# A change to a kernel

A Trainium2 kernel in raw Bass. Each change is traced through the code before it is run; then its result is given, and at the end why.

## The inputs

From the reference program:

~~~python
kernel_name = 'mk_conv_preact_d2_conv_nhwc128_r4_c935c3'
~~~

The reference program's inputs, by name, type and shape:

~~~text
x: float32 [16, 32, 32, 32]
L0_conv_ln_w: float32 [32]
L0_conv_ln_b: float32 [32]
L0_conv_Wq: float32 [32, 128]
L0_conv_Wk: float32 [32, 128]
L0_conv_Wv: float32 [32, 128]
L0_conv_Wg: float32 [32, 128]
L0_conv_bg: float32 [128]
L0_conv_Wo: float32 [128, 32]
L0_conv_bo: float32 [32]
L1_conv_alpha_in: float32 [1]
L1_conv_beta_in: float32 [1]
L1_conv_W_la: float32 [32, 32]
L1_conv_b_la: float32 [32]
L1_conv_W_ga: float32 [32, 32]
L1_conv_b_ga: float32 [32]
L1_conv_W_lb: float32 [32, 32]
L1_conv_b_lb: float32 [32]
L1_conv_W_gb: float32 [32, 32]
L1_conv_b_gb: float32 [32]
L1_conv_alpha_o: float32 [1]
L1_conv_beta_o: float32 [1]
L1_conv_W_go: float32 [32, 32]
L1_conv_b_go: float32 [32]
L1_conv_W_lo: float32 [32, 32]
L1_conv_b_lo: float32 [32]
~~~

## The kernel

This version passes the check below. Parts that the changes do not touch are left out, as marked.

~~~python
import concourse.bass as bass
from concourse import mybir
from contextlib import ExitStack
f32 = mybir.dt.float32
f16 = mybir.dt.float16
bf16 = mybir.dt.bfloat16
ACT = mybir.ActivationFunctionType
ALU = mybir.AluOpType
AX = mybir.AxisListType
N, L, D, H, C = 16, 32, 32, 8, 16
A2, A4 = 4, 8
SB = 4
NS = L // SB
QS = SB * A4
COLS = QS * N
HP = H // 2
EPS = 1e-5
HI, LO = 0, 1
def build(nc, x, ln_w, ln_b, Wq, Wk, Wv, Wg, bg, Wo, bo, al_in, be_in, W_la, b_la, W_ga, b_ga,
          W_lb, b_lb, W_gb, b_gb, al_o, be_o, W_go, b_go, W_lo, b_lo, out):
    ctx = ExitStack()
    with ctx:
        def sb(name, shape, dt=f32):
            return ctx.enter_context(nc.sbuf_tensor(name, shape, dt))
        sem_names = {}
        def sem(name):
            s = ctx.enter_context(nc.semaphore(name))
            sem_names[name] = s
            return s
# ... lines 30 to 37 left out
        Z = sb("Z", [128, 2, A4, 2, A2, D, SB], f16)
        t_sb = sb("t_sb", [128, 2, QS, H, N], f16)
        S_sb = sb("S_sb", [128, QS, A2, N])
        PP = sb("PP", [128, 2, QS, 128], f16)
        P2 = PP[:, 0].rearrange("p q (k m) -> p q k m", k=2)
        PT = PP[:, 1]
# ... lines 44 to 46 left out
        sums = sb("sums", [128, QS * A2])
# ... lines 48 to 79 left out
        ln_inv = sb("ln_inv", [128, A2 * SB])
        ln_mu = sb("ln_mu", [128, 2, A2 * SB])
        ln_var = sb("ln_var", [128, 2, A2 * SB])
        ln_ve = sb("ln_ve", [128, 2, A2 * SB])
        ln_rs = sb("ln_rs", [128, 2, A2 * SB])
        st1 = sb("st1", [128, 2, NS, N])
        w1_in = sb("w1_in", [128, A2, D])
        w2_in = sb("w2_in", [64, A2, D])
        w12_f = sb("w12_f", [128, 192])
        W1_bd = sb("W1_bd", [128, 2, 2, 2, D, A2], f16)
        Wgo_bd = sb("Wgo_bd", [128, 2, A2, D], f16)
        Wlo_bd = sb("Wlo_bd", [128, A2, D])
        b1_in = sb("b1_in", [128, 2, 2, D])
        b1_r = sb("b1_r", [128, 2, 2, 2, D])
        b1_s = sb("b1_s", [128, 3, 2, 2, D], bf16)
        B1 = sb("B1", [128, 2, 2, D, A2], bf16)
        ones_bf = sb("ones_bf", [128, 128], bf16)
        ones_col = sb("ones_col", [128, 1])
        col = sb("col", [128, 17])
# ... lines 99 to 101 left out
        (Bgo, Blo, Ain, Bin, Aout, Bout, V, RV, KR, KS, KT, CV, T0, BGH, RW, BOH, BLH) = range(17)
        gn_sq = th[:, :, :, :].rearrange("p k h c -> p (k h c)").rearrange("p (e m) -> p e m", e=A2)
        gn_x = [S_sb[:, 16 * k:16 * k + 16].rearrange("p q a n -> p (q a n)") for k in (0, 1)]
        z1 = [t_sb[:, k].rearrange("p q h i -> p (q h i)").rearrange("p (a n b) -> p a n b", a=A4, n=N)
              for k in (HI, LO)]
        z1f = [v.rearrange("p (f n b) -> p f n b", f=A4, n=4)
               for v in (zc[:, :, :, :, :].rearrange("p k a b d -> p (k a b d)"), sq[:, :])]
        a_buf = [u_sb[:, 2 * k:2 * k + 2].rearrange("p h q i -> p (h q i)")
                 .rearrange("p (c i) -> p c i", c=D) for k in (0, 1)]
        b_buf = [u_sb[:, 4 + 2 * k:6 + 2 * k].rearrange("p h q i -> p (h q i)")
                 .rearrange("p (c i) -> p c i", c=D) for k in (0, 1)]
        x_perm = u_sb[:, :, :, :].rearrange("p h q i -> p (h q i)").rearrange("p (b e d) -> p b e d", b=L, e=A2)
        bbd = [PP[:, :, :, :].rearrange("p k q m -> p (k q m)").bitcast(f32)
               .rearrange("p (n c j) -> p n c j", n=4, j=L), x_tok[:, :, :, :].rearrange("p a b c -> p (a b c)").rearrange("p (n c j) -> p n c j", n=4, j=L)]
        gt = [S_sb[:, 4 * k:4 * k + 4].rearrange("p q a n -> p (q a n)")
              .rearrange("p (m c a) -> p m (c a)", a=A2, m=2) for k in range(3)]
        x1_nfb = xT[:, :].rearrange("p (b f n) -> p b n f", f=A4, n=N)
        k_sb = og[:, :, :].rearrange("p h c -> p (h c)")
        kT = th[:, :, :, :].rearrange("p k h c -> p (k h c)")
        tg = Z[:, :, :, :, :, :, :].rearrange("p r f k e d b -> p (r f k e d b)").bitcast(f32)
        x2 = tg[:, 4096:8192]
        tg = tg[:, 0:4096]
        pair_n = lambda v, u: v[:, :, 2 * u:2 * u + 2]
        unit4 = lambda v, u: pair_n(v.rearrange("p (b n f) -> p b n f", n=N, f=A4), u)
        unit = lambda v, u: unit4(v, u).rearrange("p b n f -> p b (n f)")
# ... lines 127 to 131 left out
        zn_dram = nc.dram_tensor("zn_dram", [N, A4, NS, 2, A2, D * SB], f16, kind="Internal").ap()
        k_dram = nc.dram_tensor("k_dram", [D, A4, A2, N * L], f32, kind="Internal").ap()
        PS = [ctx.enter_context(nc.psum_tensor(f"PS{i}", [128, 512], f32)) for i in range(8)]
# ... lines 135 to 193 left out
        x1_sq = sem("x1_sq")
        x1_st = sem("x1_st")
        g2_ok = sem("g2_ok")
        g2_mm = sem("g2_mm")
        bbd_z = sem("bbd_z")
        z1_m = [sem("z1_m0"), sem("z1_m1")]
        z1_h = sem("z1_h")
        z1_l = [sem("z1_l0"), sem("z1_l1")]
        pj_mm = sem("pj_mm")
        pj_th = sem("pj_th")
        pj_ok = sem("pj_ok")
        bbd_ld = [sem("bbd_ld0"), sem("bbd_ld1")]
        k_mm = sem("k_mm")
        k_cp = sem("k_cp")
        k_sq = sem("k_sq")
        k_st = [sem("k_st0"), sem("k_st1")]
        kT_ld = [sem(f"kT_ld{g}") for g in range(4)]
        go_mm = sem("go_mm")
        go_th = sem("go_th")
# ... lines 213 to 221 left out
        LZ, LV = 7, 4
        LOOPS = (NS - 4) // 2
        UNITS = (0, 2, 4, 1, 3, 5, 6, 7)
        POOL_UNITS = (0, 2, 1, 3)
        NZ_MASKS, NZ_Z = 15, 3
        WTS, WTS2 = 16 * 9, 16 * 16
        def bcast(ap, axis, n):
            v = ap.unsqueeze(axis)
            return v.to_broadcast([n if i == axis else s for i, s in enumerate(v.shape)])
        edb = lambda z: z.rearrange("p e b d -> p e d b")
        def wait_zn(engine, j):
            if j == 0:
                engine.wait_ge(ln_0, LZ)
            else:
                engine.wait_ge(ln_z, LZ * j)
# ... lines 237 to 239 left out
        def sp_store(sp, j, par):
            wait_zn(sp, j)
            sp.dma_start(zn_dram.rearrange("n f s k e m -> (n f) s (k e m)")[:, bass.ds(j, 1)],
                         zn_tok[:, par].rearrange("p k e d b -> p (k e d b)").unsqueeze(1)).then_inc(zn_st[par], 16)
        def sp_period(sp, j, par, half, last=False):
            sp.wait_ge(zT_ok, j + 1)
            if j == 1:
                sp.wait_ge(s_mm, 4)
            for e in range(A2):
                rows = slice(D * e, D * e + D)
                sp.dma_start(zbd[rows, e], znT[rows]).then_inc(zbd_ld, 16)
            if not last:
                sp_store(sp, j + 1, 1 - par)
# ... lines 253 to 261 left out
        def k_store(engine, g):
            engine.wait_ge(k_cp, 2 * g + 2)
            src = k_sb.rearrange("p (s c m) -> p s c m", s=2, c=8)[:, g % 2]
            dst = k_dram[:, :, :, 128 * g:128 * g + 128]
            engine.dma_start(dst.rearrange("(c8 c4) f e m -> c4 (f e) c8 m", c4=4)
                             .rearrange("c4 i c8 m -> (c4 i) c8 m"), src).then_inc(k_st[g % 2], 16)
        def k_load(engine, g):
            engine.wait_ge(k_st[g % 2], 16 * (g // 2 + 1))
            for e in range(A2):
                engine.dma_start(kT.rearrange("p (f m) -> p f m", f=A4)[D * e:D * e + D, :, 128 * g:128 * g + 128],
                                 k_dram[:, :, e, 128 * g:128 * g + 128]).then_inc(kT_ld[g], 16)
# ... lines 273 to 306 left out
            def bbd_load(g):
                sp.wait_ge(pj_ok, 16 * (g + 1))
                if g == 0:
                    sp.wait_ge(bbd_z, 2)
                if g >= 2:
                    sp.wait_ge(k_mm, 2 * (g - 1))
                for n in range(4):
                    rows = slice(L * n, L * n + L)
                    sp.dma_start(bbd[g % 2][rows, n].rearrange("p c j -> p (c j)"),
                                 b_buf[g % 2][rows].rearrange("p c j -> p (c j)")).then_inc(bbd_ld[g % 2], 16)
# ... lines 317 to 334 left out
        def pool_ln_front(pool, j, par):
            z = zc[:, par].rearrange("p e b d -> p e (b d)").rearrange("p e (b d) -> p e b d", d=D)
            if j >= 2:
                wait_zn(pool, j - 2)
            nc.gpsimd.tensor_tensor(z, x_tok[:, :, bass.ds(j * SB, SB), :],
                                    bcast(bcast(gn_r[:, :], 1, SB), 1, A2), ALU.mult).then_inc(ln_z, 1)
            pool.wait_ge(ln_z, LZ * (j - 1) + 1)
            zf = zc[:, par].rearrange("p e b d -> p (e b) d")
            nc.gpsimd.tensor_tensor(zf, zf, bcast(gn_sh[:, :], 1, A2 * SB), ALU.add).then_inc(ln_z, 1)
        def pool_ln_back(pool, j, par):
            zf = zc[:, par].rearrange("p e b d -> p (e b) d")
            pool.wait_ge(ln_v, LV * (j + 1))
            nc.gpsimd.tensor_tensor(ln_rs[:, par], ln_ve[:, par], minus_half[:, 0:A2 * SB], ALU.pow).then_inc(ln_z, 1)
            pool.wait_ge(ln_z, LZ * (j - 1) + 3)
            nc.gpsimd.tensor_tensor(zf, zf, bcast(ln_rs[:, par], 2, D), ALU.mult).then_inc(ln_z, 1)
            pool.wait_ge(ln_z, LZ * (j - 1) + 4)
            nc.gpsimd.tensor_tensor(zf, zf, bcast(w_bc[:, :], 1, A2 * SB), ALU.mult).then_inc(ln_z, 1)
            pool.wait_ge(ln_z, LZ * (j - 1) + 5)
            nc.gpsimd.tensor_tensor(zf, zf, bcast(b_bc[:, :], 1, A2 * SB), ALU.add).then_inc(ln_z, 1)
        def pool_ln_low(pool, j, par):
            pool.wait_ge(ln_a, j + 1)
            nc.gpsimd.tensor_tensor(zn_tok[:, par, LO], edb(zc[:, par]), zn_tok[:, par, HI], ALU.subtract).then_inc(ln_z, 1)
        def pool_norm(pool, m, ks):
            pool.wait_ge(p_rec, 2 * m + ks[0] // 2 + 1)
            for k in ks:
                P = S_sb[:, 8 * k:8 * k + 8].rearrange("p q a n -> p (q a) n")
                nc.gpsimd.tensor_tensor(P, P, bcast(rden[:, 32 * k:32 * k + 32], 2, N), ALU.mult).then_inc(p_nrm, 1)
        def p_low(engine, ops, m, ks):
            for k in ks:
                P = S_sb[:, 8 * k:8 * k + 8].rearrange("p q a n -> p q (a n)")
                engine.wait_ge(p_hi, 4 * m + k + 1)
                ops.tensor_tensor(P2[:, 8 * k:8 * k + 8, LO], P, P2[:, 8 * k:8 * k + 8, HI],
                                  ALU.subtract).then_inc(p_lo, 1)
        def pool_sqx(pool, s):
            pool.wait_ge(x1_ok, s + 1)
            v = xT[:, bass.ds(s * COLS, COLS)]
            nc.gpsimd.tensor_tensor(sqx[:, :], v, v, ALU.mult).then_inc(x1_sq, 1)
        def pool_period(pool, j, par, tail=True, LN=True, stats=True):
            if LN and not (j == 0):
                pool_ln_front(pool, j + 1, 1 - par)
# ... lines 375 to 389 left out
        def z1_norm(engine, ops, g, done):
            for n in range(4 * g, 4 * g + 4):
                ops.tensor_scalar(z1f[g % 2][:, :, n % 4], xT[:, :].rearrange("p (b f n) -> p f b n", f=A4, n=N)[:, :, :, n],
                                  g2[:, 10, n:n + 1], g2[:, 11, n:n + 1], ALU.mult, ALU.add).then_inc(done, 1)
        def z1_low(engine, ops, g, done):
            halves = 2 if g == 0 else 1
            for k in range(halves):
                fs = slice(A4 // halves * k, A4 // halves * (k + 1))
                engine.wait_ge(z1_h, g + k + 1 + (g > 0))
                ops.tensor_tensor(z1[LO][:, fs, 4 * g:4 * g + 4], z1f[g % 2][:, fs], z1[HI][:, fs, 4 * g:4 * g + 4],
                                  ALU.subtract).then_inc(done, 1)
        def pool_clear2():
            zeros = lambda v: nc.gpsimd.memset(v, 0.0)
            zeros(B1[:, :, :, :, :].rearrange("p k m d e -> p (k m d e)").bitcast(f32))
            zeros(W1_bd[:, :, :, :, :, :].rearrange("p l k m d e -> p (l k m d e)").bitcast(f32))
            zeros(Wgo_bd[:, :, :, :].rearrange("p l e d -> p (l e d)").bitcast(f32))
            zeros(Wlo_bd[:, :, :].rearrange("p e d -> p (e d)"))
            nc.gpsimd.memset(ones_bf[:, :], 1.0)
            nc.gpsimd.memset(ones_col[:, :], 1.0)
            nc.gpsimd.memset(allsum[:, 0], 1.0 / (A2 * N * D))
            nc.gpsimd.memset(allsum[:, 1], 1.0 / (N * L * L * D)).then_inc(zeros_w2, 1)
        @block.gpsimd
        def _(pool):
            nc.gpsimd.memset(minus_half[:, :], -0.5).then_inc(zeros_z, 1)
# ... lines 414 to 458 left out
            nc.gpsimd.memset(bbd[0].rearrange("p n c j -> p (n c j)"), 0.0).then_inc(bbd_z, 1)
            pool.wait_ge(g2_ok, 15)
            z1_norm(pool, nc.gpsimd, 1, z1_m[1])
            pool.wait_ge(z1_l[0], 2)
            z1_norm(pool, nc.gpsimd, 2, z1_m[1])
            pool.wait_ge(z1_l[0], 3)
            z1_norm(pool, nc.gpsimd, 3, z1_m[1])
            z1_low(pool, nc.gpsimd, 2, z1_l[1])
            z1_low(pool, nc.gpsimd, 3, z1_l[1])
            pool.wait_ge(k_ok, 4)
            nc.gpsimd.tensor_tensor(col[:, KR:KR + 1], col[:, RV:RV + 1], minus_half[:, 0:1], ALU.pow).then_inc(rsq_k, 1)
            for u in POOL_UNITS:
                pool.wait_ge(lo_g, UNITS.index(u) + 1)
                nc.gpsimd.tensor_tensor(unit4(x2, u), unit4(x2, u), pair_n(x1_nfb, u), ALU.add).then_inc(x2_ok[0], 1)
        def act_ln_square(act, j, par):
            act.wait_ge(ln_v, LV * j + 2)
            nc.scalar.activation(sq[:, 0:512], zc[:, par].rearrange("p e b d -> p (e b d)"),
                                 ACT.Square).then_inc(ln_q, 1)
        def act_ln_high(act, j, par, half):
            if j == 0:
                act.wait_ge(ln_0, 6)
            else:
                act.wait_ge(ln_z, LZ * (j - 1) + 6)
            if j >= 2:
                act.wait_ge(zn_st[par], 16 * half)
            nc.scalar.copy(zn_tok[:, par, HI], edb(zc[:, par])).then_inc(ln_a, 1)
        def act_znT(act, j):
            if j == 1:
                act.wait_ge(zbd_ld, 64)
            act.wait_ge(zT_mm, j + 1)
            src = bank_w[:, :].bitcast(f16).rearrange("p (k n f) -> p k f n", f=A4, n=N)
            dst = znT[:, :, :].rearrange("p k c -> p (k c)").rearrange("p (k f n) -> p k f n", f=A4, n=N)
            nc.scalar.copy(dst, src).then_inc(zT_ok, 1)
        def act_weights(act):
            for r in range(2):
                nc.scalar.copy(Wv_p[:, r::2, r], wv_in[:, r::2]).then_inc(wprep_a, 1)
            act.wait_ge(wT_mm, 4)
            nc.scalar.mul(w12_f[:, 64:128], PS[6][:, 64:128], 0.5)
            nc.scalar.copy(w12_f[:, 0:64], PS[6][:, 0:64])
            nc.scalar.copy(w12_f[:, 128:192], PS[6][:, 128:192]).then_inc(wprep_a, 1)
# ... lines 499 to 501 left out
            def u_copies(ks):
                for k in ks:
                    act.wait_ge(u_mm, 8 * s + k + 1)
                    nc.scalar.copy(u_sb[:, :, 4 * k:4 * k + 4].rearrange("p h q i -> p q h i"),
                                   bank_u(k)[:, :].rearrange("p (q h i) -> p q h i", q=4, h=H)).then_inc(u_ok, 1)
            def p_high(ks):
                for k in ks:
                    act.wait_ge(p_nrm, 4 * m + k + 1)
                    if m >= 1:
                        act.wait_ge(pt_mm, 4 * (m - 1) + k + 1)
                    nc.scalar.copy(P2[:, 8 * k:8 * k + 8, HI],
                                   S_sb[:, 8 * k:8 * k + 8].rearrange("p q a n -> p q (a n)")).then_inc(p_hi, 1)
            def t_high(hs):
                for h in hs:
                    act.wait_ge(t_mm, H * j + h + 1)
                    nc.scalar.copy(t_sb[:, HI, :, h], bank_tg(h)[:, :].rearrange("p (q i) -> p q i", i=N)).then_inc(t_hi, 1)
            def exps(ks):
                for k in ks:
                    act.wait_ge(s_sub, 4 * j + k + 1)
                    v = S_sb[:, 8 * k:8 * k + 8].rearrange("p q a n -> p (q a n)")
                    nc.scalar.activation(v, v, ACT.Exp).then_inc(s_exp, 1)
            def gates(ks):
                for k in ks:
                    act.wait_ge(g_mm, HP * j + k + 1)
                    nc.scalar.activation(th[:, par, k], bank_tg(H + k)[:, :], ACT.Tanh, bias=bg_h[:, :],
                                         scale=0.5).then_inc(g_th, 1)
            def PT_copy(k):
                act.wait_ge(pt_mm, 4 * s + k + 1)
                nc.scalar.copy(PT[:, 8 * k:8 * k + 8].rearrange("p q m -> p (q m)"),
                               bank_b(k)[:, :].bitcast(f16)).then_inc(pt_ok[1], 1)
# ... lines 532 to 583 left out
        def _(act):
# ... lines 585 to 591 left out
            def xT_copy(i):
                act.wait_ge(xT_mm, i + 1)
                nc.scalar.copy(xT[:, COLS * i:COLS * i + COLS].rearrange("p (b f n) -> p b f n", f=A4, n=N),
                               PS[2 + i % 2][:, :].rearrange("p (b n f) -> p b f n", f=A4, n=N)).then_inc(xT_ok, 1)
# ... lines 596 to 629 left out
            nc.scalar.activation(sqx[:, :], xT[:, (NS - 1) * COLS:], ACT.Square).then_inc(x1_sq, 1)
            act.wait_ge(g2_ok, 12)
            nc.scalar.activation(g2[:, 6], g2[:, 5], ACT.Sqrt).then_inc(rsq, 1)
            nc.scalar.activation(scrap[:, 0:1], minus_half[:, 0:1], ACT.Tanh)
            def z1_high(g):
                if g == 0:
                    act.wait_ge(z1_m[0], 4)
                else:
                    act.wait_ge(z1_m[1], 4 * g)
                halves = 2 if g == 0 else 1
                for k in range(halves):
                    fs = slice(A4 // halves * k, A4 // halves * (k + 1))
                    nc.scalar.copy(z1[HI][:, fs, 4 * g:4 * g + 4], z1f[g % 2][:, fs]).then_inc(z1_h, 1)
            z1_high(0)
            def gates(g):
                for f in range(A4):
                    if A4 * g + f in (2, 6, 13):
                        z1_high((2, 6, 13).index(A4 * g + f) + 1)
                    i = A4 * g + f
                    act.wait_ge(pj_mm, i + 1)
                    if i >= 3:
                        act.wait_ge(pj_ok, 2 * (i - 2))
                    nc.scalar.activation(gt[i % 3].rearrange("p m x -> p (m x)"), PS[i % 3][:, 0:256],
                                         ACT.Tanh, scale=0.5).then_inc(pj_th, 1)
            def k_copies(g):
                if g == 0:
                    act.wait_ge(z1_l[1], 2)
                for h in range(2):
                    i = 2 * g + h
                    act.wait_ge(k_mm, i + 1)
                    if g >= 2:
                        act.wait_ge(k_st[g % 2], 16)
                    dst = k_sb.rearrange("p (s c m) -> p s c m", s=2, c=8)[:, g % 2, 4 * h:4 * h + 4]
                    nc.scalar.activation(dst.rearrange("p c m -> p (c m)"), PS[3 + i % 4][:, :], ACT.Identity,
                                         accum_out=ksum[:, 0, i:i + 1]).then_inc(k_cp, 1)
                    nc.scalar.activation(sq[:, 512 * h:512 * h + 512], PS[3 + i % 4][:, :], ACT.Square,
                                         accum_out=ksum[:, 1, i:i + 1]).then_inc(k_sq, 1)
# ... lines 667 to 672 left out
            k_copies(2)
            act.wait_ge(g2_ok, 9)
            def out_gates(js):
                for j in js:
                    act.wait_ge(go_mm, j + 1)
                    nc.scalar.activation(unit4(tg, j), unit_ps(PS[j % 3]), ACT.Tanh,
                                         bias=col[:, BGH:BGH + 1], scale=0.5).then_inc(go_th, 1)
            out_gates(range(0, 6))
            k_copies(3)
            out_gates((6, 7))
            act.wait_ge(k_ok, 8)
            for u in UNITS:
                act.wait_ge(lo_mm, UNITS.index(u) + 1)
                nc.scalar.activation(unit4(x2, u), unit_ps(bank_lo(u)), ACT.Identity, bias=col[:, CV:CV + 1], scale=col[:, KS:KS + 1]).then_inc(lo_s, 1)
            for i in range(0, NS, 2):
                act.wait_ge(x2_mm, i + 1)
                nc.scalar.copy(out_tok[:, :, SB * i:SB * i + SB].rearrange("p e b d -> p b e d"),
                               PS[1 + i % 3][:, :].rearrange("p (b e d) -> p b e d", b=SB, e=A2)).then_inc(x2_cp[0], 1)
        def dve_ln_centre(dve, j, par):
            z = zc[:, par].rearrange("p e b d -> p (e b) d")
            if j == 0:
                dve.wait_ge(ln_0, 2)
            else:
                dve.wait_ge(ln_z, LZ * (j - 1) + 2)
            nc.vector.tensor_reduce(ln_mu[:, par], z, op=ALU.add, axis=AX.X).then_inc(ln_v, 1)
            dve.wait_ge(ln_v, LV * j + 1)
            nc.vector.scalar_tensor_tensor(out=z, in0=bcast(ln_mu[:, par], 2, D), scalar=-1.0 / D, in1=z,
                                           op0=ALU.mult, op1=ALU.add).then_inc(ln_v, 1)
        def dve_ln_rstd(dve, j, par):
            dve.wait_ge(ln_q, j + 1)
            nc.vector.tensor_reduce(ln_var[:, par], sq[:, 0:512].rearrange("p (t d) -> p t d", d=D), op=ALU.add,
                                    axis=AX.X).then_inc(ln_v, 1)
            dve.wait_ge(ln_v, LV * j + 3)
            nc.vector.tensor_scalar(ln_ve[:, par], ln_var[:, par], 1.0 / D, EPS, ALU.mult, ALU.add).then_inc(ln_v, 1)
        def dve_sums(dve, m, ks):
            for k in ks:
                dve.wait_ge(s_exp, 4 * m + k + 1)
                nc.vector.tensor_reduce(sums[:, 32 * k:32 * k + 32], S_sb[:, 8 * k:8 * k + 8]
                                        .rearrange("p q a n -> p (q a) n"), op=ALU.add, axis=AX.X).then_inc(p_sum, 1)
        def dve_stats(dve, s):
            dve.wait_ge(x1_ok, s + 1)
            nc.vector.tensor_reduce(st1[:, 0, bass.ds(s, 1)].rearrange("p s n -> p (s n)"),
                                    xT[:, bass.ds(s * COLS, COLS)].rearrange("p (q n) -> p n q", n=N),
                                    op=ALU.add, axis=AX.X).then_inc(x1_st, 1)
            dve.wait_ge(x1_sq, s + 1)
            nc.vector.tensor_reduce(st1[:, 1, bass.ds(s, 1)].rearrange("p s n -> p (s n)"),
                                    sqx[:, :].rearrange("p (q n) -> p n q", n=N),
                                    op=ALU.add, axis=AX.X).then_inc(x1_st, 1)
        def dve_reciprocal(dve, m, half):
            dve.wait_ge(p_sum, 4 * m + 2 * half + 2)
            if m >= 1:
                dve.wait_ge(p_nrm, 4 * m)
            nc.vector.reciprocal(rden[:, 64 * half:64 * half + 64], sums[:, 64 * half:64 * half + 64]).then_inc(p_rec, 1)
        def dve_gate_weights(dve):
            dve.wait_ge(wprep_a, 6)
            nc.vector.tensor_tensor(Wg_s[:, LO], wg_in[:, :, :].rearrange("p h c -> p (h c)"), Wg_s[:, HI],
                                    ALU.subtract).then_inc(wprep, 1)
        def dve_period(dve, j, par, tail=True, B=True, A=True, LN=True, stats=True):
            s, m = j - 2, j - 1
            for i, k in enumerate((0, 2)):
                if B:
                    dve.wait_ge(pt_mm, 4 * s + k + 1)
                    nc.vector.tensor_copy(PT[:, 8 * k:8 * k + 8].rearrange("p q m -> p (q m)"),
                                          bank_b(k)[:, :].bitcast(f16)).then_inc(pt_ok[0], 1)
                if tail:
                    dve_sums(dve, m, (2 + i,))
# ... lines 739 to 749 left out
            def gate_o(ks):
                for k in ks:
                    dve.wait_ge(o_mm, HP * s + k + 1)
                    dve.wait_ge(g_th, HP * s + k + 1)
                    nc.vector.scalar_tensor_tensor(out=og[:, k], in0=th[:, par, k], scalar=1.0, in1=bank_o(k)[:, :],
                                                   op0=ALU.add, op1=ALU.mult).then_inc(o_ok, 1)
# ... lines 756 to 772 left out
            for k in range(4 if A else 0):
                S = bank_s(k)[:, :].rearrange("p (r n) -> p r n", n=N)
# ... lines 775 to 789 left out
                                               op0=ALU.add, op1=ALU.add).then_inc(x1_ok, 1)
        WP1 = 3 + 4 + 1 + 1
        WPREP2 = 16 + 12 + 1 + 5 + 3
        def dve_weights2(dve):
            dve.wait_ge(zeros_w2, 1)
            dve.wait_ge(wprep_a, 9)
            for g in range(A2):
                rows = slice(D * g, D * g + D)
                for kind in range(2):
                    nc.vector.tensor_copy(W1_bd[rows, HI, kind, :, :, g].rearrange("p m d -> p (m d)"),
                                          w12_f[rows, 64 * kind:64 * kind + 64]).then_inc(wprep2, 1)
                nc.vector.tensor_copy(Wgo_bd[rows, HI, g], w12_f[rows, 128:160]).then_inc(wprep2, 1)
                nc.vector.tensor_copy(Wlo_bd[rows, g], w12_f[rows, 160:192]).then_inc(wprep2, 1)
            dve.wait_ge(wprep2, 16)
            for g in range(A2):
                rows = slice(D * g, D * g + D)
                for kind in range(2):
                    nc.vector.tensor_tensor(W1_bd[rows, LO, kind, :, :, g].rearrange("p m d -> p (m d)"),
                                            w12_f[rows, 64 * kind:64 * kind + 64],
                                            W1_bd[rows, HI, kind, :, :, g].rearrange("p m d -> p (m d)"),
                                            ALU.subtract).then_inc(wprep2, 1)
                nc.vector.tensor_tensor(Wgo_bd[rows, LO, g], w12_f[rows, 128:160], Wgo_bd[rows, HI, g],
                                        ALU.subtract).then_inc(wprep2, 1)
        def dve_biases2(dve):
            dve.wait_ge(wts2_in, WTS2)
            nc.vector.tensor_scalar(b1_in[:, 1], b1_in[:, 1], 0.5, None, ALU.mult).then_inc(wprep2, 1)
            n = 16 + 12 + 1
            rest = b1_in[:, :, :, :]
            for r in range(3):
# ... lines 819 to 831 left out
        def zero(v):
            return nc.vector.memset(v, 0.0)
        @block.vector
        def _(dve):
# ... lines 836 to 838 left out
            def gn_reduce(out, v):
                return nc.vector.tensor_reduce(out, v.rearrange("p (b d) -> p d b", d=D), op=ALU.add, axis=AX.X)
# ... lines 841 to 886 left out
            dve.wait_ge(ln_a, 1)
            nc.vector.tensor_tensor(zn_tok[:, 0, LO], edb(zc[:, 0]), zn_tok[:, 0, HI], ALU.subtract).then_inc(ln_0, 1)
            dve.wait_ge(wprep_a, 4)
            for g in range(A2):
# ... lines 891 to 896 left out
            dve.wait_ge(wts_in, WTS)
            nc.vector.tensor_scalar(Wo_h[:, :], wo_in[:, :], 0.5, None, ALU.mult).then_inc(wprep, 1)
            dve_ln_rstd(dve, 1, 1)
            for j in range(3):
# ... lines 901 to 907 left out
            def step(n, ins):
                ins.then_inc(g2_ok, 1)
                dve.wait_ge(g2_ok, n)
            dve.wait_ge(x1_st, 2 * NS)
            step(1, nc.vector.tensor_reduce(g2[:, 0:2], st1[:, :, :, :].rearrange("p k s n -> p k n s"),
                                            op=ALU.add, axis=AX.X))
            dve.wait_ge(g2_mm, 1)
            mean, mean_sq = PS[0][:, 0:N], PS[0][:, N:2 * N]
            step(2, nc.vector.tensor_copy(g2[:, 2], mean))
            step(3, nc.vector.tensor_tensor(g2[:, 4], g2[:, 2], g2[:, 2], ALU.mult))
            nc.vector.scalar_tensor_tensor(out=g2[:, 5], in0=mean_sq, scalar=EPS, in1=g2[:, 4],
                                           op0=ALU.add, op1=ALU.subtract).then_inc(g2_ok, 1)
            nc.vector.tensor_tensor(g2[:, 8], mean_sq, g2[:, 4], ALU.subtract).then_inc(g2_ok, 1)
            dve.wait_ge(g2_ok, 4)
            step(6, nc.vector.reciprocal(g2[:, 7], g2[:, 5]))
            step(7, nc.vector.tensor_tensor(g2[:, 9], g2[:, 8], g2[:, 7], ALU.mult))
            step(8, nc.vector.tensor_reduce(col[:, V:V + 1], g2[:, 9], op=ALU.add, axis=AX.X))
            nc.vector.tensor_scalar(col[:, BGH:BGH + 1], col[:, Bgo:Bgo + 1], 0.5, None, ALU.mult).then_inc(g2_ok, 1)
            dve.wait_ge(g2_mm, 2)
            step(10, nc.vector.tensor_scalar(col[:, RV:RV + 1], PS[1][:, 0:1], EPS, None, ALU.add))
            step(11, nc.vector.reciprocal(col[:, T0:T0 + 1], col[:, RV:RV + 1]))
            step(12, nc.vector.tensor_scalar(g2[:, 5], g2[:, 7], col[:, T0:T0 + 1], None, ALU.mult))
            dve.wait_ge(rsq, 2)
            step(13, nc.vector.tensor_scalar(g2[:, 10], g2[:, 6], col[:, Ain:Ain + 1], None, ALU.mult))
            step(14, nc.vector.scalar_tensor_tensor(out=g2[:, 4], in0=g2[:, 2], scalar=-1.0, in1=g2[:, 10],
                                                    op0=ALU.mult, op1=ALU.mult))
            step(15, nc.vector.tensor_scalar(g2[:, 11], g2[:, 4], col[:, Bin:Bin + 1], None, ALU.add))
            z1_norm(dve, nc.vector, 0, z1_m[0])
            z1_low(dve, nc.vector, 0, z1_l[0])
            dve.wait_ge(g2_mm, 3)
            nc.vector.tensor_copy(col[:, RW:RW + 1], PS[2][:, 0:1]).then_inc(g2_ok, 1)
            nc.vector.tensor_scalar(col[:, BOH:BOH + 1], col[:, Bout:Bout + 1], 0.5, None, ALU.mult).then_inc(g2_ok, 1)
            nc.vector.tensor_scalar(col[:, BLH:BLH + 1], col[:, Blo:Blo + 1], 0.5, None, ALU.mult).then_inc(g2_ok, 1)
            for i in range(4 * A4):
                g, f = divmod(i, A4)
                if f == 0 and g >= 2:
                    dve.wait_ge(k_mm, 2 * (g - 1))
                    dve.wait_ge(bbd_ld[g % 2], 64 * (g // 2))
                dve.wait_ge(pj_th, i + 1)
                lin = PS[i % 3][:, 256:512].rearrange("p (m c a) -> p m c a", a=A2, m=2)
                for m, dst in ((0, a_buf), (1, b_buf)):
                    nc.vector.scalar_tensor_tensor(out=dst[g % 2][:, :, A2 * f:A2 * f + A2],
                                                   in0=gt[i % 3][:, m].rearrange("p (c a) -> p c a", a=A2),
                                                   scalar=1.0, in1=lin[:, m], op0=ALU.add,
                                                   op1=ALU.mult).then_inc(pj_ok, 1)
                if i == 2:
                    z1_low(dve, nc.vector, 1, z1_l[0])
            def kstep(n, ins):
                ins.then_inc(k_ok, 1)
                dve.wait_ge(k_ok, n)
            dve.wait_ge(k_cp, 8)
            dve.wait_ge(k_sq, 8)
            kstep(1, nc.vector.tensor_reduce(ksum2[:, :], ksum[:, :, :], op=ALU.add, axis=AX.X))
            dve.wait_ge(ks_mm, 1)
            kstep(2, nc.vector.tensor_copy(g2[:, 0, 0:2], PS[7][:, 0:2]))
            kstep(3, nc.vector.scalar_tensor_tensor(out=col[:, V:V + 1], in0=g2[:, 0, 0:1], scalar=g2[:, 0, 0:1],
                                                    in1=g2[:, 0, 1:2], op0=ALU.mult, op1=ALU.subtract))
# ... lines 965 to 967 left out
            kstep(6, nc.vector.tensor_scalar(col[:, KS:KS + 1], col[:, KR:KR + 1], col[:, Aout:Aout + 1], 0.5,
                                             ALU.mult, ALU.mult))
            dve.wait_ge(g2_ok, 18)
            kstep(7, nc.vector.tensor_scalar(col[:, KT:KT + 1], col[:, KS:KS + 1], col[:, T0:T0 + 1],
                                             col[:, BOH:BOH + 1], ALU.mult, ALU.add))
# ... lines 973 to 982 left out
            for i in range(1, NS, 2):
                dve.wait_ge(x2_mm, i + 1)
                nc.vector.tensor_copy(out_tok[:, :, SB * i:SB * i + SB].rearrange("p e b d -> p b e d"),
                                      PS[1 + i % 3][:, :].rearrange("p (b e d) -> p b e d", b=SB, e=A2)
                                      ).then_inc(x2_cp[1], 1)
        def mm(o, l, r, start=True, stop=True):
            return nc.tensor.matmul(o, l, r, start=start, stop=stop)
        def split_mm(o, wt, mv):
            mm(o, wt[HI], mv[HI], True, False)
            mm(o, wt[LO], mv[HI], False, False)
            return mm(o, wt[HI], mv[LO], False, True)
        def pe_znT(pe, j, par):
            wait_zn(pe, j)
            if j >= 3:
                pe.wait_ge(x1_ok, j - 2)
            zt = bank_w[:, :].bitcast(f16)
            tok = zn_tok[:, par].rearrange("p k e d b -> p k (e d) b")
            for k in (HI, LO):
                for b in range(SB):
                    at = 128 * (SB * k + b)
                    last = nc.tensor.transpose(zt[:, at:at + 128], tok[:, k, :, b], ident16[:, :])
            last.then_inc(zT_mm, 1)
        def pe_t(pe, j, hs=range(H)):
            if hs[0] == 0:
                pe.wait_ge(zT_ok, j + 1)
            for h in hs:
                if h >= 3:
                    pe.wait_ge(t_lo, H * j + h - 2)
                elif j >= 1:
                    pe.wait_ge(g_th, HP * (j - 1) + h + 2)
                split_mm(bank_tg(h)[:, :], [A_bd[:, k, h].rearrange("p e d -> p (e d)") for k in (HI, LO)],
                         [znT[:, k] for k in (HI, LO)]).then_inc(t_mm, 1)
        def pe_gate(pe, j, ks):
            for k in ks:
                if k < 3:
                    pe.wait_ge(t_lo, H * j + H - 2 + k)
                else:
                    pe.wait_ge(g_th, HP * j + 1)
            for n, (w, z) in enumerate(((HI, HI), (LO, HI), (HI, LO))):
                for k in ks:
                    rows = slice(D * k, D * k + D)
                    last = mm(bank_tg(H + k)[:, :], Wg_s[rows, w], znT[rows, z], n == 0, n == 2)
                    if n == 2:
                        last.then_inc(g_mm, 1)
# ... lines 1027 to 1042 left out
        def pe_PT(pe, s, ks):
            if ks[0] == 0 and s >= 1:
                pe.wait_ge(o_ok, HP * s)
            for k in ks:
                pe.wait_ge(p_lo, 4 * s + k + 1)
                if k >= 2:
                    pe.wait_ge(pt_ok[k % 2], 2 * s + 1)
                for q in range(8 * k, 8 * k + 8):
                    last = nc.tensor.transpose(bank_b(k)[:, :].bitcast(f16)[:, 128 * (q % 8):128 * (q % 8) + 128],
                                               P2[:, q].rearrange("p k m -> p (k m)"), ident16[:, :])
                last.then_inc(pt_mm, 1)
# ... lines 1054 to 1067 left out
        def pe_o(pe, s):
            pe.wait_ge(u_ok, 8 * (s + 1))
            for r in range(2):
                for c in range(HP):
                    for k in range(A2):
                        rows = slice(D * k, D * k + D)
                        last = mm(bank_o(k)[32 * c:32 * c + 32],
                                  Wv_p[rows, 2 * c + r].rearrange("p r c -> p (r c)"),
                                  u_sb[rows, 2 * c + r].rearrange("p q i -> p (q i)"), r == 0, r == 1)
                        if r == 1 and c == HP - 1:
                            last.then_inc(o_mm, 1)
        def pe_out(pe, s):
            for k in range(A2):
                pe.wait_ge(o_ok, HP * s + k + 1)
                last = mm(bank_w[D * k:D * k + D], Wo_h[:, :], og[:, k])
            last.then_inc(w_mm, 1)
# ... lines 1084 to 1117 left out
        def _(pe):
            pe.wait_ge(wts_in, WTS)
            pe.wait_ge(zeros_z, NZ_MASKS)
            for k in range(2):
                last = nc.tensor.transpose(PS[4][:, D * k:D * k + D], wq_in[:, k], ident[0:D, 0:D])
            last.then_inc(wT_mm, 1)
            pe.wait_ge(gn_ok, 4)
            mm(PS[0][:, 0:2 * D], seqsum[:, :], gn_sum[:, :, :].rearrange("p k d -> p (k d)")).then_inc(gn_mm, 1)
            pe.wait_ge(xp_ok, A2)
            for i in range(NS):
                if i >= 2:
                    pe.wait_ge(xT_ok, i - 1)
                for b in range(SB):
                    last = nc.tensor.transpose(PS[2 + i % 2][:, 128 * b:128 * b + 128],
                                               x_perm[:, SB * i + b].rearrange("p e d -> p (e d)"), ident[:, :])
                last.then_inc(xT_mm, 1)
                if i == 5:
                    pe_znT(pe, 0, 0)
                if i == 4:
                    pe.wait_ge(wprep, 3)
                    for h in range(H):
                        last = mm(PS[1][:, D * h:D * h + D], wqTm[:, h], wkT[:, :])
                    last.then_inc(wT_mm, 1)
            pe.wait_ge(wts2_in, WTS2)
            nc.tensor.transpose(PS[6][:, 0:128], w1_in[:, :, :].rearrange("p g d -> p (g d)"),
# ... lines 1143 to 1150 left out
                for i in range(2):
                    pe_period(pe, 2 * it + 3 + i, 1 - i, it + i)
            for j in range(NS - 1, NS + 2):
                pe_period(pe, j, j % 2, j // 2 - 1, A=j < NS)
            pe.wait_ge(wprep2, WPREP2)
            pe.wait_ge(g2_ok, 1)
            mm(PS[0][:, 0:2 * N], chsum[:, :], g2[:, 0:2].rearrange("p k n -> p (k n)")).then_inc(g2_mm, 1)
            pe.wait_ge(g2_ok, 8)
            mm(PS[1][:, 0:1], allsum[:, 0], col[:, V:V + 1]).then_inc(g2_mm, 1)
            mm(PS[2][:, 0:1], Wlo_bd[:, :, :].rearrange("p e d -> p (e d)"), ones_col[:, :]).then_inc(g2_mm, 1)
            pe.wait_ge(g2_ok, 10)
            def project(g):
                for f in range(A4):
                    i = A4 * g + f
                    news = f == 0 or i == A4 // 2
                    if i == 2:
                        pe.wait_ge(g2_ok, 16)
                    if i >= 3:
                        pe.wait_ge(pj_ok, 2 * (i - 2))
                    o = PS[i % 3][:, :]
                    zz = [z1[p][:, f, 4 * g:4 * g + 4].rearrange("p n b -> p (n b)") for p in (HI, LO)]
                    W = [W1_bd[:, p].rearrange("p k m d e -> p (k m d e)") for p in (HI, LO)]
                    mm(o, ones_bf[:, :], B1[:, :, :, :, :].rearrange("p k m d e -> p (k m d e)"), True, False)
                    if news:
                        pe.wait_ge(z1_h, 1 + f // 4 if g == 0 else g + 2)
                    mm(o, zz[HI], W[HI], False, False)
                    mm(o, zz[HI], W[LO], False, False)
                    if news:
                        pe.wait_ge(z1_l[g // 2], (1 + f // 4, 3, 1, 2)[g])
                    mm(o, zz[LO], W[HI], False, True).then_inc(pj_mm, 1)
            def triangle(g):
                pe.wait_ge(bbd_ld[g % 2], 64 * (g // 2 + 1))
                for h in range(2):
                    i = 2 * g + h
                    if i >= 4:
                        pe.wait_ge(k_sq, i - 3)
                    for c in range(16 * h, 16 * h + 16):
                        c8, c4 = divmod(c, 4)
                        last = mm(PS[3 + i % 4][L * c4:L * c4 + L, 128 * (c8 % 4):128 * (c8 % 4) + 128],
                                  a_buf[g % 2][:, c], bbd[g % 2][:, :, c])
                    last.then_inc(k_mm, 1)
            project(0)
            project(1)
            triangle(0)
            project(2)
            triangle(1)
            project(3)
            triangle(2)
            def out_gates(js):
                for j in js:
                    if j < 3:
                        pe.wait_ge(pj_ok, 64)
                    else:
                        pe.wait_ge(go_th, j - 2)
                    split_mm(PS[j % 3][:, :], [Wgo_bd[:, p].rearrange("p e d -> p (e d)") for p in (HI, LO)],
                             [z1_u(p, j) for p in (HI, LO)]
                             ).then_inc(go_mm, 1)
            out_gates(range(0, 6))
            triangle(3)
            out_gates((6,))
            pe.wait_ge(k_ok, 1)
            mm(PS[7][:, 0:2], allsum[:, 1], ksum2[:, :]).then_inc(ks_mm, 1)
            out_gates((7,))
            def lo(u):
                mm(bank_lo(u)[:, :], Wlo_bd[:, :, :].rearrange("p e d -> p (e d)"), kT_u(u)).then_inc(lo_mm, 1)
            for u, engine_sem, n in ((0, k_ok, 2),
                                     (2, go_th, 8),
# ... lines 1218 to 1222 left out
            for i in range(NS):
# ... lines 1224 to 1228 left out
                for b in range(SB):
                    at = 128 * (SB * i + b)
                    last = nc.tensor.transpose(PS[1 + i % 3][:, 128 * b:128 * b + 128], x2[:, at:at + 128], ident[:, :])
                last.then_inc(x2_mm, 1)
_INS = ["x", "L0_conv_ln_w", "L0_conv_ln_b", "L0_conv_Wq", "L0_conv_Wk", "L0_conv_Wv", "L0_conv_Wg", "L0_conv_bg",
        "L0_conv_Wo", "L0_conv_bo", "L1_conv_alpha_in", "L1_conv_beta_in", "L1_conv_W_la", "L1_conv_b_la",
        "L1_conv_W_ga", "L1_conv_b_ga", "L1_conv_W_lb", "L1_conv_b_lb", "L1_conv_W_gb", "L1_conv_b_gb",
        "L1_conv_alpha_o", "L1_conv_beta_o", "L1_conv_W_go", "L1_conv_b_go", "L1_conv_W_lo", "L1_conv_b_lo"]
def kernel(**inputs):
# ... lines 1238 to 1242 left out
    for name in _INS:
        a = _np.ascontiguousarray(inputs[name])
        arrays[f"in_{name}"] = a
        args.append(nc.dram_tensor(f"in_{name}", a.shape, mybir.dt.from_np(a.dtype), kind="ExternalInput").ap())
    out = nc.dram_tensor("out_x", (N, L, L, D), f32, kind="ExternalOutput").ap()
# ... lines 1248 to 1251 left out
~~~

## The check

Each version is built for the chip and then run in the instruction-level simulator with its race detector on. The run must end, and the outputs must be finite and agree with the reference within bounds. A version can fail by a data race, a semaphore race, a deadlock, NaN or inf, wrong values, a read of memory that it has not written, or a refusal by the build. The simulator fills memory that was never written with NaN and refuses most reads of bytes that still belong to an earlier tile. The race detector takes semaphore waits and drains, with what follows from them, as order. Queue order serves between TensorE's matmuls and transposes, except in the row-tile case below; on another engine it does not order a compute instruction's write after an earlier compute instruction's read, whatever the distance. It also counts as data races, when nothing orders them, two engines on one PSUM bank and 32-partition quadrant, reads included; two matmuls from different row tiles of one tiling mode into one bank and quadrant; and two Pool instructions in which different Q7 cores both read or both write the same 16 partitions, the cores being counted from each operand's start partition. A wait on an engine's compute instruction covers its earlier compute instructions. Most reads of SBUF or PSUM bytes last written under another tensor's name are refused, padding included.

## Change 1, to the kernel above

~~~diff
--- before.py
+++ after.py
@@ -86,7 +86,7 @@
         w1_in = sb("w1_in", [128, A2, D])
         w2_in = sb("w2_in", [64, A2, D])
         w12_f = sb("w12_f", [128, 192])
-        W1_bd = sb("W1_bd", [128, 2, 2, 2, D, A2], f16)
+        W1_p = sb("W1_p", [128, 2, 2, 2, D, 2], f16)
         Wgo_bd = sb("Wgo_bd", [128, 2, A2, D], f16)
         Wlo_bd = sb("Wlo_bd", [128, A2, D])
         b1_in = sb("b1_in", [128, 2, 2, D])
@@ -114,7 +114,8 @@
         bbd = [PP[:, :, :, :].rearrange("p k q m -> p (k q m)").bitcast(f32)
                .rearrange("p (n c j) -> p n c j", n=4, j=L), x_tok[:, :, :, :].rearrange("p a b c -> p (a b c)").rearrange("p (n c j) -> p n c j", n=4, j=L)]
         gt = [S_sb[:, 4 * k:4 * k + 4].rearrange("p q a n -> p (q a n)")
-              .rearrange("p (m c a) -> p m (c a)", a=A2, m=2) for k in range(3)]
+              .rearrange("p (m c a) -> p m (c a)", a=A2, m=2) for k in range(4)]
+        bank_p = lambda i: PS[(0, 1, 2, 7)[i % 4]]
         x1_nfb = xT[:, :].rearrange("p (b f n) -> p b n f", f=A4, n=N)
         k_sb = og[:, :, :].rearrange("p h c -> p (h c)")
         kT = th[:, :, :, :].rearrange("p k h c -> p (k h c)")
@@ -401,7 +402,7 @@
         def pool_clear2():
             zeros = lambda v: nc.gpsimd.memset(v, 0.0)
             zeros(B1[:, :, :, :, :].rearrange("p k m d e -> p (k m d e)").bitcast(f32))
-            zeros(W1_bd[:, :, :, :, :, :].rearrange("p l k m d e -> p (l k m d e)").bitcast(f32))
+            zeros(W1_p[:, :, :, :, :, :].rearrange("p l k m d e -> p (l k m d e)").bitcast(f32))
             zeros(Wgo_bd[:, :, :, :].rearrange("p l e d -> p (l e d)").bitcast(f32))
             zeros(Wlo_bd[:, :, :].rearrange("p e d -> p (e d)"))
             nc.gpsimd.memset(ones_bf[:, :], 1.0)
@@ -647,9 +648,9 @@
                         z1_high((2, 6, 13).index(A4 * g + f) + 1)
                     i = A4 * g + f
                     act.wait_ge(pj_mm, i + 1)
-                    if i >= 3:
-                        act.wait_ge(pj_ok, 2 * (i - 2))
-                    nc.scalar.activation(gt[i % 3].rearrange("p m x -> p (m x)"), PS[i % 3][:, 0:256],
+                    if i >= 4:
+                        act.wait_ge(pj_ok, 2 * (i - 3))
+                    nc.scalar.activation(gt[i % 4].rearrange("p m x -> p (m x)"), bank_p(i)[:, 0:256],
                                          ACT.Tanh, scale=0.5).then_inc(pj_th, 1)
             def k_copies(g):
                 if g == 0:
@@ -796,7 +797,7 @@
             for g in range(A2):
                 rows = slice(D * g, D * g + D)
                 for kind in range(2):
-                    nc.vector.tensor_copy(W1_bd[rows, HI, kind, :, :, g].rearrange("p m d -> p (m d)"),
+                    nc.vector.tensor_copy(W1_p[rows, HI, kind, :, :, g % 2].rearrange("p m d -> p (m d)"),
                                           w12_f[rows, 64 * kind:64 * kind + 64]).then_inc(wprep2, 1)
                 nc.vector.tensor_copy(Wgo_bd[rows, HI, g], w12_f[rows, 128:160]).then_inc(wprep2, 1)
                 nc.vector.tensor_copy(Wlo_bd[rows, g], w12_f[rows, 160:192]).then_inc(wprep2, 1)
@@ -804,9 +805,9 @@
             for g in range(A2):
                 rows = slice(D * g, D * g + D)
                 for kind in range(2):
-                    nc.vector.tensor_tensor(W1_bd[rows, LO, kind, :, :, g].rearrange("p m d -> p (m d)"),
+                    nc.vector.tensor_tensor(W1_p[rows, LO, kind, :, :, g % 2].rearrange("p m d -> p (m d)"),
                                             w12_f[rows, 64 * kind:64 * kind + 64],
-                                            W1_bd[rows, HI, kind, :, :, g].rearrange("p m d -> p (m d)"),
+                                            W1_p[rows, HI, kind, :, :, g % 2].rearrange("p m d -> p (m d)"),
                                             ALU.subtract).then_inc(wprep2, 1)
                 nc.vector.tensor_tensor(Wgo_bd[rows, LO, g], w12_f[rows, 128:160], Wgo_bd[rows, HI, g],
                                         ALU.subtract).then_inc(wprep2, 1)
@@ -934,24 +935,24 @@
             step(15, nc.vector.tensor_scalar(g2[:, 11], g2[:, 4], col[:, Bin:Bin + 1], None, ALU.add))
             z1_norm(dve, nc.vector, 0, z1_m[0])
             z1_low(dve, nc.vector, 0, z1_l[0])
-            dve.wait_ge(g2_mm, 3)
-            nc.vector.tensor_copy(col[:, RW:RW + 1], PS[2][:, 0:1]).then_inc(g2_ok, 1)
-            nc.vector.tensor_scalar(col[:, BOH:BOH + 1], col[:, Bout:Bout + 1], 0.5, None, ALU.mult).then_inc(g2_ok, 1)
-            nc.vector.tensor_scalar(col[:, BLH:BLH + 1], col[:, Blo:Blo + 1], 0.5, None, ALU.mult).then_inc(g2_ok, 1)
             for i in range(4 * A4):
                 g, f = divmod(i, A4)
                 if f == 0 and g >= 2:
                     dve.wait_ge(k_mm, 2 * (g - 1))
                     dve.wait_ge(bbd_ld[g % 2], 64 * (g // 2))
                 dve.wait_ge(pj_th, i + 1)
-                lin = PS[i % 3][:, 256:512].rearrange("p (m c a) -> p m c a", a=A2, m=2)
+                lin = bank_p(i)[:, 256:512].rearrange("p (m c a) -> p m c a", a=A2, m=2)
                 for m, dst in ((0, a_buf), (1, b_buf)):
                     nc.vector.scalar_tensor_tensor(out=dst[g % 2][:, :, A2 * f:A2 * f + A2],
-                                                   in0=gt[i % 3][:, m].rearrange("p (c a) -> p c a", a=A2),
+                                                   in0=gt[i % 4][:, m].rearrange("p (c a) -> p c a", a=A2),
                                                    scalar=1.0, in1=lin[:, m], op0=ALU.add,
                                                    op1=ALU.mult).then_inc(pj_ok, 1)
                 if i == 2:
                     z1_low(dve, nc.vector, 1, z1_l[0])
+            dve.wait_ge(g2_mm, 3)
+            nc.vector.tensor_copy(col[:, RW:RW + 1], PS[0][:, 0:1]).then_inc(g2_ok, 1)
+            nc.vector.tensor_scalar(col[:, BOH:BOH + 1], col[:, Bout:Bout + 1], 0.5, None, ALU.mult).then_inc(g2_ok, 1)
+            nc.vector.tensor_scalar(col[:, BLH:BLH + 1], col[:, Blo:Blo + 1], 0.5, None, ALU.mult).then_inc(g2_ok, 1)
             def kstep(n, ins):
                 ins.then_inc(k_ok, 1)
                 dve.wait_ge(k_ok, n)
@@ -1157,27 +1158,38 @@
             mm(PS[0][:, 0:2 * N], chsum[:, :], g2[:, 0:2].rearrange("p k n -> p (k n)")).then_inc(g2_mm, 1)
             pe.wait_ge(g2_ok, 8)
             mm(PS[1][:, 0:1], allsum[:, 0], col[:, V:V + 1]).then_inc(g2_mm, 1)
-            mm(PS[2][:, 0:1], Wlo_bd[:, :, :].rearrange("p e d -> p (e d)"), ones_col[:, :]).then_inc(g2_mm, 1)
             pe.wait_ge(g2_ok, 10)
+            def bias1(i):
+                if i >= 4:
+                    pe.wait_ge(pj_ok, 2 * (i - 3))
+                mm(bank_p(i)[:, :], ones_bf[:, :], B1[:, :, :, :, :].rearrange("p k m d e -> p (k m d e)"), True, False)
+            def tile1(i, r, w, z):
+                g, f = divmod(i, A4)
+                rows = slice(64 * r, 64 * r + 64)
+                return mm(bank_p(i)[:, :].rearrange("p (x e) -> p x e", e=A2)[:, :, 2 * r:2 * r + 2],
+                          z1[z][rows, f, 4 * g:4 * g + 4].rearrange("p n b -> p (n b)"),
+                          W1_p[rows, w].rearrange("p k m d e -> p (k m d) e"), False, z == LO)
             def project(g):
-                for f in range(A4):
-                    i = A4 * g + f
-                    news = f == 0 or i == A4 // 2
-                    if i == 2:
-                        pe.wait_ge(g2_ok, 16)
-                    if i >= 3:
-                        pe.wait_ge(pj_ok, 2 * (i - 2))
-                    o = PS[i % 3][:, :]
-                    zz = [z1[p][:, f, 4 * g:4 * g + 4].rearrange("p n b -> p (n b)") for p in (HI, LO)]
-                    W = [W1_bd[:, p].rearrange("p k m d e -> p (k m d e)") for p in (HI, LO)]
-                    mm(o, ones_bf[:, :], B1[:, :, :, :, :].rearrange("p k m d e -> p (k m d e)"), True, False)
-                    if news:
-                        pe.wait_ge(z1_h, 1 + f // 4 if g == 0 else g + 2)
-                    mm(o, zz[HI], W[HI], False, False)
-                    mm(o, zz[HI], W[LO], False, False)
-                    if news:
-                        pe.wait_ge(z1_l[g // 2], (1 + f // 4, 3, 1, 2)[g])
-                    mm(o, zz[LO], W[HI], False, True).then_inc(pj_mm, 1)
+                for i in range(A4 * g, A4 * g + A4, 2):
+                    f = i % A4
+                    for phase in range(2):
+                        for w, z in ((HI, HI), (LO, HI), (HI, LO)):
+                            if phase == 0 and w == HI and f in (0, 4):
+                                if z == HI:
+                                    pe.wait_ge(z1_h, 1 + f // 4 if g == 0 else g + 2)
+                                else:
+                                    pe.wait_ge(z1_l[g // 2], (1 + f // 4, 3, 1, 2)[g])
+                            for k in range(2):
+                                last = tile1(i + k, k ^ phase, w, z)
+                                if phase == 1 and z == LO:
+                                    last.then_inc(pj_mm, 1)
+                        if phase == 0 and i + 2 < 4 * A4:
+                            bias1(i + 2)
+                            bias1(i + 3)
+                        elif phase == 0:
+                            pe.wait_ge(pj_ok, 2 * (i - 1))
+                            mm(PS[0][:, 0:1], Wlo_bd[:, :, :].rearrange("p e d -> p (e d)"),
+                               ones_col[:, :]).then_inc(g2_mm, 1)
             def triangle(g):
                 pe.wait_ge(bbd_ld[g % 2], 64 * (g // 2 + 1))
                 for h in range(2):
@@ -1189,6 +1201,8 @@
                         last = mm(PS[3 + i % 4][L * c4:L * c4 + L, 128 * (c8 % 4):128 * (c8 % 4) + 128],
                                   a_buf[g % 2][:, c], bbd[g % 2][:, :, c])
                     last.then_inc(k_mm, 1)
+            bias1(0)
+            bias1(1)
             project(0)
             project(1)
             triangle(0)
@@ -1198,6 +1212,8 @@
             triangle(2)
             def out_gates(js):
                 for j in js:
+                    if j == 0:
+                        pe.wait_ge(g2_ok, 16)
                     if j < 3:
                         pe.wait_ge(pj_ok, 64)
                     else:
~~~

### Trace

**Step 1. Hunks in order.**
- `W1_bd [128,2,2,2,D,A2]` becomes `W1_p [128,2,2,2,D,2]`, f16, 2048 to 1024 bytes per partition.
- `gt` goes from 3 to 4 slots of `S_sb`; `bank_p(i)` names PS 0, 1, 2, 7.
- `pool_clear2` zeroes `W1_p`.
- ACT `gates` uses `gt[i % 4]`, `bank_p(i)`, and waits `pj_ok` 2(i-3) for i >= 4.
- `dve_weights2` fills `W1_p` with last index `g % 2`.
- DVE moves the RW/BOH/BLH block (`g2_ok` 16 to 18) after the loop; RW is read from PS[0].
- PE drops the early PS[2] matmul; `bias1`, `tile1` and a new `project` appear.
- `bias1(0)`, `bias1(1)` precede `project(0)`; `out_gates` waits `g2_ok` 16 at j == 0.

**Step 2. Weights and shapes.** Is the product the same? A4 = 8, so i runs 0..31. `W1_p[rows, w]` for r covers partitions 64r..64r+63, that is g = 2r and 2r+1, stored at e = 0 and 1. The output slice `[:, :, 2 * r:2 * r + 2]` of x = 128, e = 4 places them at e = 2r and 2r+1, which is the old column order (k m d e). Moving operand: 64 partitions by 256; stationary: 64 by 4*32 = 128. Output is 128 by 256 inside one bank, fp32. Both operands start at partition 0 or 64, legal row positions. The off-diagonal entries are zeroed by `zeros(W1_p...)`, viewed as 256 f32, before `zeros_w2`. The `wprep2` count is unchanged, and PE waits `WPREP2` before the first use. The algebra agrees.

**Step 3. Accumulation bits.** `bias1` has start=True over all 512 columns and 128 partitions, so every bit is set after it. All six `tile1` calls per bank use start=False and add. The stop at phase 0's end changes no bits; the Trainium skill's PSUM page says `last_mm` has no observable effect. For tile i, three products go to each half: HI·HI, LO weight·HI, HI weight·LO. Nothing clears the bank before its readers are done (step 5).

**Step 4. Row tiles in one bank.** Can r=0 and r=1 meet in one bank? Pair i=0: phase 0 sends r=0 to PS0 and r=1 to PS1; phase 1 sends r=1 to PS0 and r=0 to PS1. Within a phase each bank sees one row tile. Between the phases come `bias1(2)` and `bias1(3)`, which use all 128 rows and are of another tiling mode. Queue order holds from a phase-0 tile to the full-array matmul, and from that to phase 1, since only different row tiles of one mode escape it. So the phases are ordered through it. Last pair i=30: `i + 2 < 32` fails, and the `elif` puts the 128-row `Wlo_bd` matmul there, serving the same purpose. Between pairs, phase 1 of pair 0 (PS0, PS1) and phase 0 of pair 2 (PS2, PS7) share no bank. What remains is reliance on a full-array matmul as the separator, not on a semaphore.

**Step 5. Bank and slot reuse.** `bias1(4)` targets PS0 and waits `pj_ok` 2, so DVE finished tile 0, which itself followed `pj_th` 1; ACT's read is covered too. `bias1(18)` in pair 16 waits 30, so tile 14 (also PS2) is done. `bias1(31)` waits 56, tile 27, PS7. `gt`: ACT at i=4 waits 2, so tile 0's slot is free; at i=31 it waits 56, tile 27. `gt[3]` is `S_sb[:, 12:16]`, written by ACT before DVE reads.

**Step 6. PS7 newly used.** Could an older reader still hold it? `bias1(3)` follows PE's `g2_ok` 10; DVE's step 1 follows `x1_st` 2*NS, and the last statistics wait on `x1_sq`, whose last increment is ACT's. Earlier work on both engines is therefore covered. Triangle banks are 3 + i % 4, at most 6. The later PS[7] `ks_mm` matmul follows `out_gates`' `pj_ok` 64. PS0 and PS1 statistics reads end by `g2_ok` 5 and 10, before `bias1(0)`. Which bank `bank_lo` picks is left out; its use follows `pj_ok` 64.

**Step 7. z1 waits.** The old `news` fired at f == 0 or i == 4; now f in (0, 4), phase 0. i=0: `z1_h` 1, `z1_l[0]` 1. i=4: both 2. i=8: `z1_h` 3, `z1_l[0]` 3. i=16: `z1_h` 4, `z1_l[1]` 1; i=24: 5 and 2. The LO-weight product reads only HI data already waited for. Phase 1 reads the same f pair, so it is covered.

**Step 8. Deadlock.** `project(0)` pair 2 (phase 0) needs `pj_ok` 2 and 4, tiles 0 and 1, whose `pj_mm` fired in pair 0's phase 1. DVE's `z1_low(1)` after i=2 needs `z1_h` 3, issued by ACT before gate 2; Pool's normalisation for that needs `g2_ok` 15 only. `project(1)`'s last pair issues `bias1(16)` and `bias1(17)`, waiting 26 and 28: tiles 12 and 13, needing no triangle. DVE at i=16 waits `k_mm` 2, from `triangle(0)`, which follows; at i=24 waits 4, from `triangle(1)` before `project(3)`. `project(2)`'s last pair waits at most 44, tile 21, after `k_mm` 2 is delivered. No cycle shows. The ordering of ACT's gates and k_copies is in left-out lines.

**Step 9. Increments of pj_mm.** Tiles i and i+1 increment from different row tiles: can i+1 fire first? The Trainium skill's TensorE page says matmuls, concurrent row tiles included, complete in program order, so `pj_mm` counts them in order. The printed `pe_o` uses `o_mm` in the same pattern.

**Step 10. Moved block.** The Wlo matmul writes PS[0] after `pj_ok` 58, so tile 28, the last PS0 user, is done. DVE then waits `g2_mm` 3 after tile 31 and copies; that is the sixteenth `g2_ok` increment. `out_gates` j=0 waits 16 before overwriting PS[0]. `dve.wait_ge(g2_ok, 18)` still precedes BOH use. ACT's `g2_ok` 9 needs nothing moved. PE needs DVE's loop end, and DVE needs only matmuls issued earlier: no cycle.

**Step 11. Weighing.** No fault was followed to a failure. The riskiest access is phase 1's other row tile accumulating into the bank that phase 0 wrote; it is closed by `bias1(i + 2)` / `bias1(i + 3)`, and by the `Wlo_bd` matmul for i=30. If that separator were not counted as order, a data race would come first. The forecast is a pass.

Verdict before the run: it passes the check (chance of passing: 77 in 100).

### Result

The version failed with a data race.

~~~text
PsumBankConflict: PSUM bank conflict (core 0): PE WRITE(PS0) and the earlier PE WRITE(PS0) both use PSUM bank 0, partitions 0-31, and nothing orders them: the earlier instruction is PE instruction #2230 and engine PE is only synchronized with PE instructions through #2223. PSUM collision: two Tensor Engine matmuls from different row tiles (stationary operands at SBUF partitions 0 and 64, tiling mode 64x128) write the same PSUM bank quadrant (partitions 0-127 and 0-127) without ordering. The PE array runs different row tiles of one tiling mode concurrently; on trn2 this is NRT error 1004 (PSUM_COLLISION) at 4 or more fp32 columns per matmul and silently wrong sums at 1-2 columns.
Prior Instruction I-4887 :  PE Matmult wait:S[z1_l0]>=1 out=[dt.float32@PS0_set:[[512, 128], [4, 128], [1, 2]]] in=[dt.float16@W1_p_set:[[512, 64], [1, 256]], dt.float16@t_sb_set+4096:[[8192, 64], [1, 128]]] start_tensor_calc=False stop_tensor_calc=True tile_size=(64, 128) tile_position=(0, 0) 
Current Instruction I-4891 :  PE Matmult out=[dt.float32@PS0_set+2:[[512, 128], [4, 128], [1, 2]]] in=[dt.float16@W1_p_set+32768:[[512, 64], [1, 256]], dt.float16@t_sb_set+524288:[[8192, 64], [1, 128]]] start_tensor_calc=False stop_tensor_calc=False tile_size=(64, 128) tile_position=(64, 0) 
~~~

## Trying a fix

Both writes in the message belong to tile 0 in PS0. The prior one, I-4887 at `tile_position=(0, 0)`, is phase 0's last product from row tile 0. The current one, I-4891 at `(64, 0)`, is phase 1's first from row tile 64. The new `k ^ phase` in `tile1(i + k, k ^ phase, w, z)` sends both row tiles into each bank. Between them stand only `tile1(1, 1, ...)`, `bias1(2)` and `bias1(3)`, with no wait, so PE is known finished only through #2223, short of #2230. The full-array matmuls are no separator, nor is the `Wlo_bd` matmul in the last pair. A repair that keeps both row tiles in each bank must make PE wait for phase 0's completion, or drain, in all sixteen pairs. A semaphore on phase 0's final products, waited for after the biases, supplies this and keeps the packing.

~~~diff
--- before.py
+++ after.py
@@ -202,4 +202,5 @@
         z1_l = [sem("z1_l0"), sem("z1_l1")]
         pj_mm = sem("pj_mm")
+        pj_half = sem("pj_half")
         pj_th = sem("pj_th")
         pj_ok = sem("pj_ok")
@@ -1174,4 +1175,6 @@
                     f = i % A4
                     for phase in range(2):
+                        if phase == 1:
+                            pe.wait_ge(pj_half, i + 2)
                         for w, z in ((HI, HI), (LO, HI), (HI, LO)):
                             if phase == 0 and w == HI and f in (0, 4):
@@ -1182,6 +1185,6 @@
                             for k in range(2):
                                 last = tile1(i + k, k ^ phase, w, z)
-                                if phase == 1 and z == LO:
-                                    last.then_inc(pj_mm, 1)
+                                if z == LO:
+                                    last.then_inc(pj_mm if phase == 1 else pj_half, 1)
                         if phase == 0 and i + 2 < 4 * A4:
                             bias1(i + 2)
~~~

Each pair adds two counts to `pj_half`, so `i + 2` is exactly what phase 0 of pair i has issued, and both banks are settled before phase 1. The next row tile into a bank, four tiles on, is ordered by `pj_ok` in `bias1`. PE waits only for its own earlier matmuls, so no cycle arises, and `pj_mm` is unchanged. One more semaphore is used. A second fault in the moved RW block or in PS7's reuse, which rests on left-out lines, is the main risk. Chance of passing: 85 in 100.

The patched version stopped with an error in the simulator.

~~~text
RuntimeError: I-4892: start=False matmul into PS0 outside an open accumulation group in that PSUM bank (none started, already stopped, or the data belongs to another group): missing start=True?
~~~

### A second try, on top of the first

The first try's cause stands and its fault is gone: the run passes the old conflict, which hid this one. The number has moved from I-4891 to I-4892 for the same matmul, phase 1's first into PS0, with the added wait before it. `bias1(0)` opened one group over the whole bank. In `tile1` the flag `z == LO` also sets stop in phase 0, so I-4887 of the first message, which showed `stop_tensor_calc=True`, closed that group although it wrote half the columns. Phase 1 then adds with `start=False` to a stopped group, and so in every bank and pair. The stop must come only on phase 1's HI·LO product. Phase 1 is where `k ^ phase` differs from the tile's parity, so `r != i % 2` names it in `tile1`.

~~~diff
--- before.py
+++ after.py
@@ -1170,5 +1170,5 @@
                 return mm(bank_p(i)[:, :].rearrange("p (x e) -> p x e", e=A2)[:, :, 2 * r:2 * r + 2],
                           z1[z][rows, f, 4 * g:4 * g + 4].rearrange("p n b -> p (n b)"),
-                          W1_p[rows, w].rearrange("p k m d e -> p (k m d) e"), False, z == LO)
+                          W1_p[rows, w].rearrange("p k m d e -> p (k m d) e"), False, z == LO and r != i % 2)
             def project(g):
                 for i in range(A4 * g, A4 * g + A4, 2):
~~~

Each bank now has one start, in `bias1`, and one stop, on its last matmul: r=1 for an even tile and r=0 for an odd one. Biases in between go to other banks. The bits and sums are unaltered, and `pj_half` still orders the row tiles. The risk is that the stop names only half the columns, which matters if groups are closed by column; the error on the other half speaks for the whole bank. The moved RW block is still unproven. Chance of passing: 83 in 100.

The patched version passed the check.

The last run confirms that waits on `pj_half`, with one stop per projection tile, pass the check; the version was not run on a chip. This cures the race. By the same rules, waiting for `i + 1` before the even tile and `i + 2` before the odd one should also do; that was not run. "its fault is gone" was early for the pairs not yet reached: the second run ended at the same matmul, and only the last shows the conflict gone in all sixteen pairs. The last run also passes with the moved RW block and with PS7's reuse, part of which rests on left-out lines.

## Why change 1 failed

The check's statement decides the race: queue order does not serve between different row tiles of one tiling mode that write one bank and quadrant. The PSUM page likewise leaves synchronization of different row tiles to software, and reports measured error 1004 for such unordered writes at four or more columns. Before the change the full-array `W1_bd` products gave each bank a single row position. Whether the intervening full-array `bias1` matmuls would separate the row tiles on silicon was not tried.

The second rule is the simulator's: a stop on all 128 partitions closes the bank's group, and a later `start=False` write there needs an open one. On the chip the stop flag has no observable effect, so the second try's edit satisfies only the simulator; the wait on `pj_half` is what orders the row tiles.

The trace in hindsight. Step 4 went wrong. It found the right pair, then closed it with "Queue order holds from a phase-0 tile to the full-array matmul, and from that to phase 1". This chained two queue-order links into an order between two row tiles, assuming that a matmul of another tiling mode works as a separator. The stated check takes waits and drains as order and withholds queue order between different row tiles of one tiling mode in one bank and quadrant. `bias1(i + 2)` writes other banks, and its `pj_ok` wait is absent for i + 2 < 4 and afterwards covers only tiles of earlier pairs, so nothing waits on phase 0 of the pair at hand. The step itself noted reliance "not on a semaphore" and step 11 ranked this race first, yet the forecast was a pass. Step 11 was wrong in the same way where it called the access "closed by" the biases and the `Wlo_bd` matmul.

Step 3 judged the early stop by the chip's bits alone, where it changes nothing. It did not ask whether the simulator would still count the bank's group as open. The patched version needed both the wait and the later stop.

To carry over. When matmuls from different row tiles of one tiling mode write one bank and quadrant, look for a semaphore wait or a drain that covers the earlier matmul's completion before the other row tile writes. This check does not take an intervening full-array matmul as such an order. For the simulator, check too that the stop flag comes only on the last matmul of the bank's group, even where earlier ones finish their own columns.
